# A change to a kernel

A Trainium2 kernel in Tile for eight cores. Each change is traced through the code before it is run; then its result is given, and at the end why.

## The inputs

From the reference program:

~~~python
kernel_name = 'mk_recurrent_d1_jaxref_r4_6bab86'
~~~

The reference program's inputs, by name, type and shape, before any split over the cores:

~~~text
L0_attn_x: bfloat16 [2, 2048, 256]
L0_attn_in_proj_w: bfloat16 [1024, 256]
L0_attn_conv_w: bfloat16 [512, 4]
L0_attn_conv_b: bfloat16 [512]
L0_attn_x_proj_w: bfloat16 [48, 512]
L0_attn_dt_proj_w: bfloat16 [512, 16]
L0_attn_dt_proj_b: bfloat16 [512]
L0_attn_A_log: bfloat16 [512, 16]
L0_attn_D: bfloat16 [512]
L0_attn_out_proj_w: bfloat16 [256, 512]
L0_attn_mlp_w1: bfloat16 [1024, 256]
L0_attn_mlp_w2: bfloat16 [256, 1024]
L0_ffn_gate_w: bfloat16 [256, 8]
L0_ffn_gate_b: bfloat16 [8]
L0_ffn_w1: bfloat16 [8, 256, 1024]
L0_ffn_b1: bfloat16 [8, 1024]
L0_ffn_w2: bfloat16 [8, 1024, 256]
L0_ffn_b2: bfloat16 [8, 256]
~~~

## The kernel

This version passes the check below.

~~~python
import numpy as np
import ml_dtypes
import concourse.bass as bass
from concourse import mybir
BF = mybir.dt.bfloat16
F32 = mybir.dt.float32
ACT = mybir.ActivationFunctionType
ALU = mybir.AluOpType
NJ = 4
TB = 64
TC = 512
EPS_LN = 1e-5
EPS_RMS = 1.1920929e-07
GROUPS = [list(range(8))]
def input_shard_spec():
    return {"L0_attn_A_log": (("core_b", "hbm"), None)}
def _constants():
    ident = np.eye(128)
    sel = np.zeros((128, 4, 32))
    mask = np.zeros((128, 4, 8))
    sele = np.zeros((128, 8, 128))
    for c in range(8):
        for s in range(16):
            for j in range(4):
                sel[c * 16 + s, j, c * 4 + j] = 1.0
    for d in range(128):
        m = d % 32
        mask[d, m % 4, m // 4] = -1.0
    for e in range(8):
        sele[e, e, :] = 1.0
    ones = np.ones((128, 128))
    parts = [ident, ones, sel.reshape(128, -1), mask.reshape(128, -1), sele.reshape(128, -1)]
    return np.concatenate(parts, axis=1).astype(ml_dtypes.bfloat16)
def kernel(tc, ins, outs):
    nc = tc.nc
    out = outs[0]
    g = lambda n: ins["L0_" + n]
    x_d = g("attn_x")
    pid = nc.sync.partition_id()
    V, S, G, T = nc.vector, nc.scalar, nc.gpsimd, nc.tensor
    cst_np = _constants()
    cst_d = nc.inline_tensor(cst_np, name="cst_tab")
    hm_np = np.ones((8, 24, 1), np.float32)
    hm_np[0, 0:6] = 0.0
    hm_d = nc.inline_tensor(hm_np, name="halo_tab")
    from contextlib import ExitStack
    es = ExitStack()
    with es:
        W = es.enter_context(tc.sbuf_pool(name="w", bufs=1))
        K = es.enter_context(tc.sbuf_pool(name="keep", bufs=1))
        H = es.enter_context(tc.sbuf_pool(name="head", bufs=2))
        M = es.enter_context(tc.sbuf_pool(name="scan", bufs=2))
        P = es.enter_context(tc.psum_pool(name="mm", bufs=3))
        PD = es.enter_context(tc.psum_pool(name="pd", bufs=2))
        PY = es.enter_context(tc.psum_pool(name="py", bufs=1))
        es.enter_context(tc.manual_schedule())
        def mmps(shape, dt=F32):
            return P.tile(shape, dt, name="mm", tag="mm")
        S.preload_act_table_set("natural_log_exp_and_others")
        xt = K.tile([128, NJ, 256], BF, name="xt")
        xv = x_d.rearrange("b (j u) c -> b u j c", j=NJ)
        for b in range(2):
            nc.sync.dma_start(out=xt[b * TB:(b + 1) * TB, 0:1, :], in_=xv[b, bass.ds(pid * TB, TB), 0:1, :])
        xh0 = K.tile([6, 256], BF, name="xh0")
        xhr = K.tile([18, 256], BF, name="xhr")
        off0 = (pid * TB + (TC - 3)) % TC
        for b in range(2):
            nc.sync.dma_start(out=xh0[b * 3:b * 3 + 3, :], in_=x_d[b, bass.ds(off0, 3), :])
        cst = W.tile([128, 416], BF, name="cst")
        sele_t = W.tile([128, 1024], BF, name="sele_t")
        nc.scalar.dma_start(out=cst[:], in_=cst_d[:, 0:416])
        ident = cst[:, 0:128]
        ones = cst[:, 128:256]
        sel = cst[:, 256:384].rearrange("p (j m) -> p j m", j=4)
        maskj = cst[:, 384:416]
        sele = sele_t[:].rearrange("p (e m) -> p e m", e=8)
        stage = W.tile([128, 7168], BF, name="stage", tag="stage")
        win_n = stage[:, 0:2048].rearrange("p (a b) -> p a b", a=8)
        winv = g("attn_in_proj_w").rearrange("(k p) c -> p k c", p=128)
        nc.scalar.dma_start(out=win_n[:, 0:4, :], in_=winv[:, 0:4, :])
        cw = W.tile([128, 4, 5], BF, name="cw")
        nc.gpsimd.dma_start(out=cw[:, :, 0:4], in_=g("attn_conv_w").rearrange("(k p) c -> p k c", p=128))
        nc.gpsimd.dma_start(out=cw[:, :, 4:5], in_=g("attn_conv_b").rearrange("(k p o) -> p k o", p=128, o=1))
        hmask = K.tile([6, 1], F32, name="hmask")
        nc.sync.dma_start(out=hmask[:], in_=hm_d[bass.ds(pid, 1), 0:6, :].rearrange("a p o -> (a p) o"))
        xpw_n = W.tile([48, 512], BF, name="xpw_n")
        nc.scalar.dma_start(out=xpw_n[:], in_=g("attn_x_proj_w")[:, :])
        dtw_n = W.tile([128, 4, 16], BF, name="dtw_n")
        nc.gpsimd.dma_start(out=dtw_n[:], in_=g("attn_dt_proj_w").rearrange("(k p) c -> p k c", p=128))
        dtw = W.tile([17, 512], BF, name="dtw")
        nc.gpsimd.dma_start(out=dtw[16:17, :], in_=g("attn_dt_proj_b").rearrange("(o d) -> o d", o=1))
        alog = W.tile([128, 16], BF, name="alog")
        nc.gpsimd.dma_start(out=alog[:], in_=g("attn_A_log")[:, :])
        nc.sync.dma_start(out=win_n[:, 4:8, :], in_=winv[:, 4:8, :])
        for b in range(2):
            nc.sync.dma_start(out=xt[b * TB:(b + 1) * TB, 1:NJ, :], in_=xv[b, bass.ds(pid * TB, TB), 1:NJ, :])
        for j in range(1, NJ):
            for b in range(2):
                r0 = ((j - 1) * 2 + b) * 3
                nc.sync.dma_start(out=xhr[r0:r0 + 3, :], in_=x_d[b, bass.ds(pid * TB + (j * TC - 3), 3), :])
        gww = W.tile([128, 2, 8], BF, name="gww")
        nc.gpsimd.dma_start(out=gww[:], in_=g("ffn_gate_w").rearrange("(k p) e -> p k e", p=128))
        gb = W.tile([128, 8], BF, name="gb")
        nc.gpsimd.dma_start(out=gb[:], in_=g("ffn_gate_b").rearrange("(o e) -> o e", o=1).to_broadcast([128, 8]))
        Dv = W.tile([128, 4], BF, name="Dv")
        nc.gpsimd.dma_start(out=Dv[:].unsqueeze(2), in_=g("attn_D").rearrange("(k p o) -> p k o", p=128, o=1))
        b1p = W.tile([128, 1024], BF, name="b1p")
        b2p = W.tile([128, 256], BF, name="b2p")
        V.memset(b1p[:], 0.0)
        V.memset(b2p[:], 0.0)
        nc.sync.dma_start(out=sele_t[:], in_=cst_d[:, 416:1440])
        nc.sync.dma_start(out=b1p[0:8, :], in_=g("ffn_b1")[:, :])
        nc.sync.dma_start(out=b2p[0:8, :], in_=g("ffn_b2")[:, :])
        w1, w2 = [None] * 8, [None] * 8
        def load_expert(e):
            w1[e] = W.tile([128, 2, 1024], BF, name="w1", bufs=3)
            w2[e] = W.tile([128, 8, 256], BF, name="w2", bufs=3)
            nc.sync.dma_start(out=w1[e][:], in_=g("ffn_w1")[e].rearrange("(k p) h -> p k h", p=128))
            nc.sync.dma_start(out=w2[e][:], in_=g("ffn_w2")[e].rearrange("(k p) d -> p k d", p=128))
        wo_n = stage[:, 2048:3072].rearrange("p (a b) -> p a b", a=2)
        m1_n = stage[:, 3072:5120].rearrange("p (a b) -> p a b", a=8)
        m2_n = stage[:, 5120:7168].rearrange("p (a b) -> p a b", a=2)
        def stats(src, n, mv, i):
            st = K.tile([n, 6], F32, name="st", bufs=2)
            V.bn_stats(st[0:n, :], src)
            V.bn_aggr(mv[0:n, i, :], st[0:n, :])
        def rstd(mv, rr):
            V.tensor_scalar(rr[:, :, 0], mv[:, :, 1], EPS_LN, None, ALU.add)
            V.tensor_scalar(rr[:, :, 1], mv[:, :, 1], 1.0 + EPS_RMS, EPS_RMS * EPS_LN, ALU.mult, ALU.add)
            f = rr[:].rearrange("p a b -> p (a b)")
            S.activation(f, f, ACT.Ln)
            S.activation(f, f, ACT.Exp, scale=-0.5)
        mv0 = K.tile([128, 2, 2], F32, name="mv0")
        rr0 = K.tile([128, 2, 2], F32, name="rr0")
        mvr = K.tile([128, 4, 2], F32, name="mvr")
        rrr = K.tile([128, 4, 2], F32, name="rrr")
        V.memset(mv0[:], 1.0)
        V.memset(mvr[:], 1.0)
        mean = [mv0[:, 0, 0:1]] + [mvr[:, i, 0:1] for i in range(3)]
        rs1 = [rr0[:, 0, 0:1]] + [rrr[:, i, 0:1] for i in range(3)]
        rs2 = [rr0[:, 0, 1:2]] + [rrr[:, i, 1:2] for i in range(3)]
        xr = K.tile([128, NJ, 2, 2, TB + 3], BF, name="xr")
        xn = K.tile([128, NJ, 256], BF, name="xn")
        lgr = K.tile([128, NJ, 8], F32, name="lgr")
        xnT = K.tile([128, 2, NJ, 128], BF, name="xnT")
        zs = K.tile([128, NJ, 4, 128], BF, name="zs")
        xdz = K.tile([128, NJ, 4, 128], BF, name="xdz")
        R = [None] * NJ
        winT = W.tile([128, 2, 1024], BF, name="winT")
        diag = W.tile([128, 20, 128], BF, name="diag")
        def win_half(h):
            ps = mmps([128, 2, 512], BF)
            for k in range(2):
                for m in range(4):
                    T.transpose(ps[:, k, m * 128:(m + 1) * 128], win_n[:, 4 * h + m, k * 128:(k + 1) * 128], ident)
            S.copy(winT[:, 0, h * 512:(h + 1) * 512], ps[:, 0, :])
            (V.tensor_copy if h == 0 else S.copy)(winT[:, 1, h * 512:(h + 1) * 512], ps[:, 1, :])
        def diag_part(eng, m):
            eng.tensor_tensor(
                diag[:, 5 * m:5 * m + 5, :], ident.unsqueeze(1).to_broadcast([128, 5, 128]),
                cw[:, m, :].unsqueeze(2).to_broadcast([128, 5, 128]), ALU.mult)
        stats(xt[:, 0, :], 128, mv0, 0)
        stats(xh0[:], 6, mv0, 1)
        rstd(mv0, rr0)
        V.tensor_mul(rr0[0:6, 1, 1:2], rr0[0:6, 1, 1:2], hmask[:])
        xrn = H.tile([128, 256], BF, name="xrn")
        V.tensor_scalar(xrn[:], xt[:, 0, :], mean[0], rs2[0], ALU.subtract, ALU.mult)
        xhn = K.tile([18, 256], BF, name="xhn")
        V.tensor_scalar(xhn[0:6, :], xh0[:], mv0[0:6, 1, 0:1], rr0[0:6, 1, 1:2], ALU.subtract, ALU.mult)
        win_half(0)
        ps = mmps([128, 2, 128 + 8], BF)
        for k in range(2):
            T.transpose(ps[:, k, 0:128], xrn[:, k * 128:(k + 1) * 128], ident)
            T.transpose(ps[:, k, 128:134], xhn[0:6, k * 128:(k + 1) * 128], ident[0:6, 0:6])
        for k in range(2):
            S.copy(xr[:, 0, k, :, 0:3], ps[:, k, 128:134].rearrange("p (b u) -> p b u", b=2))
        V.tensor_copy(xr[:, 0, :, :, 3:], ps[:, :, 0:128].rearrange("p k (b u) -> p k b u", b=2))
        diag_part(G, 2)
        diag_part(G, 3)
        diag_part(V, 0)
        diag_part(V, 1)
        xpd = W.tile([128, 4, 16], BF, name="xpd")
        xpB = W.tile([128, 4, 128], BF, name="xpB")
        xpC = W.tile([128, 4, 128], BF, name="xpC")
        aex = W.tile([128, 16], F32, name="aex")
        WA = W.tile([128, 4, 128], BF, name="WA")
        selF = W.tile([128, 8], F32, name="selF")
        def prep1():
            ps = mmps([128, 4, 48], BF)
            for m in range(4):
                T.transpose(ps[:, m, :], xpw_n[:, m * 128:(m + 1) * 128], ident[0:48, 0:48])
            S.copy(xpd[:], ps[:, :, 0:16])
            for t, o in ((xpB, 16), (xpC, 32)):
                (S.copy if o == 16 else V.tensor_copy)(
                    t[:].rearrange("p m (c s) -> p m c s", c=8),
                    ps[:, :, o:o + 16].unsqueeze(2).to_broadcast([128, 4, 8, 16]))
            ps = mmps([16, 512], BF)
            for m in range(4):
                T.transpose(ps[:, m * 128:(m + 1) * 128], dtw_n[:, m, :], ident)
            S.copy(dtw[0:16, :], ps[:])
        def prep1b():
            S.activation(aex[:], alog[:], ACT.Exp)
            V.tensor_tensor(
                WA[:].rearrange("p j (c s) -> p (j c) s", c=8),
                aex[:].unsqueeze(1).to_broadcast([128, 32, 16]),
                maskj.unsqueeze(2).to_broadcast([128, 32, 16]), ALU.mult)
        def sigm(pool, hps, n, tag):
            e = pool.tile([128, n], F32, name="e_" + tag)
            S.activation(e[:], hps, ACT.Exp, scale=-1.0)
            S.activation(e[:], e[:], ACT.Ln, bias=1.0)
            S.activation(e[:], e[:], ACT.Exp, scale=-1.0)
            return e
        def silu(pool, o, hps, n, tag):
            e = sigm(pool, hps, n, tag)
            V.tensor_tensor(o, hps, e[:], ALU.mult)
        def exchange(dst, src, pat, rep, stream):
            with tc.collective(replica_groups=GROUPS, shared_outs=[dst], sems=1, stream=stream) as cc:
                (recv,) = cc.sems
                kw = {"repeat": pat} if rep else {"rearrange": pat}
                inc = cc.remote_dma_broadcast_einops(dst, src, remote_sem=recv, **kw)
                cc.wait_inc(recv, inc, acquire=[dst])
        def pre_stats():
            for i in range(3):
                stats(xt[:, i + 1, :], 128, mvr, i)
            stats(xhr[:], 18, mvr, 3)
            rstd(mvr, rrr)
            V.tensor_scalar(xhn[:], xhr[:], mvr[0:18, 3, 0:1], rrr[0:18, 3, 1:2], ALU.subtract, ALU.mult)
            ps = mmps([128, 2, 32], BF)
            for k in range(2):
                T.transpose(ps[:, k, 0:18], xhn[:, k * 128:(k + 1) * 128], ident[0:18, 0:18])
            for k in range(2):
                S.copy(xr[:, 1:NJ, k, :, 0:3], ps[:, k, 0:18].rearrange("p (j b u) -> p j b u", j=3, b=2))
        def pre(j):
            src = xt[:, j, :]
            V.tensor_scalar(xn[:, j, :], src, mean[j], rs1[j], ALU.subtract, ALU.mult)
            if j > 0:
                xrn = H.tile([128, 256], BF, name="xrn")
                V.tensor_scalar(xrn[:], src, mean[j], rs2[j], ALU.subtract, ALU.mult)
            ps = mmps([128, 6, 128], BF)
            for k in range(2):
                if j > 0:
                    T.transpose(ps[:, k, :], xrn[:, k * 128:(k + 1) * 128], ident)
                T.transpose(ps[:, 2 + k, :], xn[:, j, k * 128:(k + 1) * 128], ident)
                T.transpose(ps[:, 4 + k, :], src[:, k * 128:(k + 1) * 128], ident)
            if j > 0:
                V.tensor_copy(xr[:, j, :, :, 3:], ps[:, 0:2, :].rearrange("p k (b u) -> p k b u", b=2))
            S.copy(xnT[:, :, j, :], ps[:, 2:4, :])
            xT = H.tile([128, 2, 128], BF, name="xT")
            S.copy(xT[:], ps[:, 4:6, :])
            yield
            ps = mmps([128, 8])
            for k in range(2):
                T.matmul(ps[:], xT[:, k, :], gww[:, k, :], start=k == 0, stop=k == 1)
            V.tensor_copy(lgr[:, j, :], ps[:])
            yield
        sw = W.tile([128, 8], F32, name="sw")
        gwT = W.tile([128, NJ, 128], BF, name="gwT")
        def gating():
            G.memset(gwT[:], 0.0)
            G.tensor_copy(selF[:], sele[:, :, 0])
            ps = mmps([128, 8])
            for k in range(2):
                T.matmul(ps[:], ones, gww[:, k, :], start=k == 0, stop=k == 1)
            V.tensor_copy(sw[:], ps[:])
            lg = K.tile([128, NJ, 8], F32, name="lg")
            m8 = K.tile([128, NJ, 8], F32, name="m8")
            for j in range(NJ):
                V.tensor_scalar(lg[:, j, :], sw[:], mean[j], None, ALU.mult)
                V.tensor_tensor(lg[:, j, :], lgr[:, j, :], lg[:, j, :], ALU.subtract)
                V.scalar_tensor_tensor(lg[:, j, :], lg[:, j, :], rs1[j], gb[:], ALU.mult, ALU.add)
                V.max(m8[:, j, :], lg[:, j, :])
            yield
            ex = K.tile([128, NJ, 8], F32, name="ex")
            sm = K.tile([128, NJ], F32, name="sm")
            V.tensor_tensor(ex[:], lg[:], m8[:, :, 0:1].to_broadcast([128, NJ, 8]), ALU.subtract)
            S.activation(ex[:].rearrange("p a b -> p (a b)"), ex[:].rearrange("p a b -> p (a b)"), ACT.Exp)
            yield
            V.tensor_reduce(sm[:], ex[:], mybir.AxisListType.X, ALU.add)
            V.reciprocal(sm[:], sm[:])
            gw = K.tile([128, NJ, 8], BF, name="gw")
            for j in range(NJ):
                V.scalar_tensor_tensor(ex[:, j, :], lg[:, j, :], m8[:, j, 1:2], ex[:, j, :], ALU.is_ge, ALU.mult)
                V.tensor_scalar(gw[:, j, :], ex[:, j, :], sm[:, j:j + 1], None, ALU.mult)
            yield
            ps = mmps([8, NJ, 128], BF)
            for j in range(NJ):
                T.transpose(ps[:, j, :], gw[:, j, :], ident)
            S.copy(gwT[0:8, :, :], ps[:])
            yield
        def head(j):
            first = j == 0
            xp = H.tile([128, 4, 2, TB + 3], BF, name="xp")
            for h in range(2):
                ps = mmps([128, 2, 2 * (TB + 3)])
                for mm in range(2):
                    m = 2 * h + mm
                    for k in range(2):
                        T.matmul(ps[:, mm, :], winT[:, k, m * 128:(m + 1) * 128],
                                 xr[:, j, k, :, :].rearrange("p b u -> p (b u)"), start=k == 0, stop=k == 1)
                (V.tensor_copy if first and h else S.copy)(
                    xp[:, 2 * h:2 * h + 2, :, :].rearrange("p m b u -> p m (b u)"), ps[:])
                if not first:
                    yield
            ps = mmps([128, 4, 128])
            for m in range(4):
                for k in range(4):
                    T.matmul(ps[:, m, :].rearrange("p (b u) -> p b u", b=2), diag[:, m * 5 + k, :], xp[:, m, :, k:k + TB], start=k == 0, stop=False)
                T.matmul(ps[:, m, :], diag[:, m * 5 + 4, :], ones, start=False, stop=True)
                if m == 1:
                    yield
            xc = H.tile([128, 4, 128], BF, name="xc")
            cps = ps[:].rearrange("p m t -> p (m t)")
            e = sigm(H, cps, 512, "h")
            if first:
                prep1()
            yield
            V.tensor_tensor(xc[:].rearrange("p m t -> p (m t)"), cps, e[:], ALU.mult)
            yield
            ps = mmps([128, 3, 128])
            for i, (wt, mo) in enumerate(((xpd, 16), (xpB, 128), (xpC, 128))):
                for m in range(4):
                    T.matmul(ps[0:mo, i, :], wt[:, m, :], xc[:, m, :], start=m == 0, stop=m == 3)
            dtl = H.tile([17, 128], BF, name="dtl")
            G.memset(dtl[:], 1.0)
            (V.tensor_copy if first else S.copy)(dtl[0:16, :], ps[0:16, 0, :])
            snd = H.tile([128, 2, 4, 4, TB], BF, name="snd", bufs=1)
            yield
            ps2 = mmps([128, 4, 128])
            for m in range(4):
                T.matmul(ps2[:, m, :], dtw[:, m * 128:(m + 1) * 128], dtl[:], start=True, stop=True)
            if first:
                prep1b()
            for b in range(2):
                S.copy(snd[:, b, :, 2:4, :],
                       ps[:, 1:3, b * TB:(b + 1) * TB].unsqueeze(1).to_broadcast([128, 4, 2, TB]))
            yield
            psf = ps2[:].rearrange("p m t -> p (m t)")
            av = H.tile([128, 512], F32, name="av", tag="e_h")
            S.activation(av[:], psf, ACT.Exp)
            (V if first else G).tensor_scalar(av[:], av[:], 1e15, None, ALU.min)
            yield
            S.activation(av[:], av[:], ACT.Ln, bias=1.0)
            yield
            V.tensor_tensor(snd[:, :, :, 0, :], ps2[:].rearrange("p q (b u) -> p b q u", b=2),
                            av[:].rearrange("p (q b u) -> p b q u", q=4, b=2), ALU.max)
            V.tensor_tensor(snd[:, :, :, 1, :], snd[:, :, :, 0, :], xc[:].rearrange("p q (b u) -> p b q u", b=2), ALU.mult)
            yield
            R[j] = M.tile([128, 8, 4, TB], BF, name="R", bufs=3)
            exchange(R[j][:].rearrange("p r k u -> p r (k u)"), snd[:].rearrange("p b q k u -> p (b q) (k u)"),
                     "R p S f -> S p R f", False, "a")
            yield
            ps = mmps([128, 4, 128])
            for m in range(4):
                for k in range(2):
                    T.matmul(ps[:, m, :].rearrange("p (b u) -> p b u", b=2), winT[:, k, 512 + m * 128:512 + (m + 1) * 128],
                             xr[:, j, k, :, 3:], start=k == 0, stop=k == 1)
            e = sigm(H, ps[:].rearrange("p m t -> p (m t)"), 512, "h")
            yield
            V.tensor_tensor(zs[:, j, :, :].rearrange("p m t -> p (m t)"), ps[:].rearrange("p m t -> p (m t)"), e[:], ALU.mult)
            t = H.tile([128, 4, 128], BF, name="xd", tag="xd")
            G.tensor_tensor(t[:], xc[:], Dv[:].unsqueeze(2).to_broadcast([128, 4, 128]), ALU.mult)
            yield
            G.tensor_tensor(xdz[:, j, :, :], t[:], zs[:, j, :, :], ALU.mult)
            yield
        hprev = [None] * 4
        Y = [K.tile([128, 8, TB], BF, name=f"Y{j}") for j in range(NJ)]
        NQ = 4 * NJ
        du = [None] * NJ
        DR, AT, HT = {}, {}, {}
        yps = {}
        def load_du(j):
            du[j] = M.tile([128, 512], BF, name="du")
            V.tensor_copy(du[j][:].rearrange("p (r u) -> p r u", r=8), R[j][:, :, 1, :])
        def load_dr(n):
            if n >= NQ:
                return
            j, jj = divmod(n, 4)
            if jj == 0:
                load_du(j)
            DR[n] = M.tile([128, 4, 512], BF, name="DR", bufs=5)
            for i in range(4):
                r0 = 32 * i + jj
                nc.sync.dma_start(out=DR[n][:, i, :],
                                  in_=du[j][r0:r0 + 29:4, :].unsqueeze(1).to_broadcast([8, 16, 512]))
        def bmul(n, eng):
            if n >= NQ:
                return
            j = n // 4
            v = DR[n][:].rearrange("p i (r u) -> p i r u", r=8)
            eng.tensor_tensor(v, v, R[j][:, :, 2, :].unsqueeze(1).to_broadcast([128, 4, 8, TB]), ALU.mult)
        PDT = {}
        def pdmm(n, i):
            if n >= NQ:
                return
            j, jj = divmod(n, 4)
            pd = PD.tile([128, 512], F32, name="pd")
            T.matmul(pd[:].rearrange("p (r u) -> p r u", r=8), WA[32 * i:32 * i + 32, jj, :],
                     R[j][32 * i:32 * i + 32, :, 0, :], start=True, stop=True)
            PDT[n, i] = pd
        def expo(n, i):
            if n >= NQ:
                return
            at = M.tile([128, 512], F32, name="at", bufs=8)
            S.activation(at[:], PDT.pop((n, i))[:], ACT.Exp)
            AT[n, i] = at
        def scan1(n, i):
            j, jj = divmod(n, 4)
            if i == 0:
                HT[n] = M.tile([128, 4, 512], BF, name="ht", bufs=3)
            init = 0.0 if j == 0 else hprev[jj][:, i:i + 1]
            V.tensor_tensor_scan(HT[n][:, i, :], AT.pop((n, i))[:], DR[n][:, i, :], init, ALU.mult, ALU.add)
        def vmul(n, eng):
            j, jj = divmod(n, 4)
            ht = HT[n]
            if j < NJ - 1:
                cy = M.tile([128, 4], F32, name=f"cy{jj}")
                V.tensor_copy(cy[:], ht[:, :, 511])
                hprev[jj] = cy
            v = ht[:].rearrange("p i (r u) -> p i r u", r=8)
            eng.tensor_tensor(v, v, R[j][:, :, 3, :].unsqueeze(1).to_broadcast([128, 4, 8, TB]), ALU.mult)
        def red(n):
            j, jj = divmod(n, 4)
            if jj == 0:
                yps[j] = PY.tile([128, 512], F32, name="yp")
            for i in range(4):
                T.matmul(yps[j][32 * i:32 * i + 32, :], sel[:, jj, :], HT[n][:, i, :], start=jj == 0, stop=jj == 3)
            if jj == 3:
                ys = M.tile([128, 8, TB], BF, name="ys")
                S.copy(ys[:].rearrange("p r u -> p (r u)"), yps[j][:])
                exchange(Y[j][:], ys[:], "R p S f -> S p R f", False, "b")
        woT = W.tile([128, 4, 256], BF, name="woT")
        m1T = W.tile([128, 2, 1024], BF, name="m1T")
        m2T = W.tile([128, 8, 256], BF, name="m2T")
        def load2():
            nc.sync.dma_start(out=wo_n, in_=g("attn_out_proj_w").rearrange("(k p) c -> p k c", p=128))
            nc.sync.dma_start(out=m1_n, in_=g("attn_mlp_w1").rearrange("(k p) c -> p k c", p=128))
            nc.sync.dma_start(out=m2_n, in_=g("attn_mlp_w2").rearrange("(k p) c -> p k c", p=128))
        def prep2():
            ps = mmps([128, 4, 256], BF)
            for m in range(4):
                for k in range(2):
                    T.transpose(ps[:, m, k * 128:(k + 1) * 128], wo_n[:, k, m * 128:(m + 1) * 128], ident)
            S.copy(woT[:], ps[:])
            yield
            for k in range(2):
                ps = mmps([128, 1024], BF)
                for m in range(8):
                    T.transpose(ps[:, m * 128:(m + 1) * 128], m1_n[:, m, k * 128:(k + 1) * 128], ident)
                S.copy(m1T[:, k, :], ps[:])
                yield
            for h in range(2):
                ps = mmps([128, 4, 256], BF)
                for mm in range(4):
                    m = h * 4 + mm
                    for k in range(2):
                        T.transpose(ps[:, mm, k * 128:(k + 1) * 128], m2_n[:, k, m * 128:(m + 1) * 128], ident)
                S.copy(m2T[:, h * 4:(h + 1) * 4, :], ps[:])
                yield
        gs = K.tile([128, NJ, 256], BF, name="gs")
        XG, GW = {}, {}
        def expert_prep(e):
            ps = mmps([128, 512])
            T.matmul(ps[:], sele[:, e, :], gwT[:].rearrange("p a t -> p (a t)"), start=True, stop=True)
            gr = H.tile([128, 512], BF, name="gr")
            S.copy(gr[:], ps[:])
            XG[e] = H.tile([128, 2, 512], BF, name="xg")
            G.tensor_tensor(XG[e][:], xnT[:].rearrange("p k a t -> p k (a t)"),
                            gr[:].unsqueeze(1).to_broadcast([128, 2, 512]), ALU.mult)
            GW[e] = H.tile([128, 512], BF, name="gwe")
            V.tensor_scalar(GW[e][:], gwT[:].rearrange("p a t -> p (a t)"), selF[:, e:e + 1], None, ALU.mult)
        def moe():
            acc = PY.tile([128, NJ, 256], F32, name="acc")
            expert_prep(0)
            yield
            for tt in range(NJ):
                T.matmul(acc[:, tt, :], gwT[:, tt, :], b2p[:], start=tt % 2 == 0, stop=False, skip_group_check=True)
            pend = []
            def second():
                hd, e, hb = pend.pop(0)
                for tt in range(NJ):
                    T.matmul(acc[:, tt, :], hd[:, tt * 128:(tt + 1) * 128], w2[e][:, hb, :],
                             start=False, stop=(e == 7 and hb == 7), skip_group_check=True)
                if hb == 7 and e + 3 < 8:
                    load_expert(e + 3)
            for e in range(8):
                for hb in range(8):
                    ps = mmps([128, 512])
                    T.matmul(ps[:], b1p[:, hb * 128:(hb + 1) * 128], GW[e][:], start=True, stop=False)
                    for k in range(2):
                        T.matmul(ps[:], w1[e][:, k, hb * 128:(hb + 1) * 128], XG[e][:, k, :], start=False, stop=k == 1)
                    hd = H.tile([128, 512], BF, name="hd", bufs=4)
                    S.activation(hd[:], ps[:], ACT.Relu)
                    pend.append((hd, e, hb))
                    if len(pend) > 2:
                        second()
                    if hb == 2 and e < 7:
                        expert_prep(e + 1)
                    yield
            while pend:
                second()
            yield
            for hh in range(2):
                silu(H, gs[:, 2 * hh:2 * hh + 2, :].rearrange("p a t -> p (a t)"),
                     acc[:, 2 * hh:2 * hh + 2, :].rearrange("p a t -> p (a t)"), 512, "h")
                yield
        x1s = [K.tile([128, 256], F32, name=f"x1_{j}") for j in range(NJ)]
        def tail(j):
            last = j == NJ - 1
            E1 = V if last else G
            yg = H.tile([128, 4, 2, TB], BF, name="yg")
            E1.tensor_tensor(yg[:], Y[j][:].rearrange("p (b q) u -> p q b u", b=2),
                             zs[:, j, :, :].rearrange("p q (b u) -> p q b u", b=2), ALU.mult)
            E1.tensor_tensor(yg[:].rearrange("p q b u -> p q (b u)"), yg[:].rearrange("p q b u -> p q (b u)"), xdz[:, j, :, :], ALU.add)
            yield
            ps = mmps([128, 256])
            for m in range(4):
                T.matmul(ps[:], yg[:, m, :, :].rearrange("p b u -> p (b u)"), woT[:, m, :], start=m == 0, stop=m == 3)
            x1 = x1s[j]
            V.tensor_tensor(x1[:], ps[:], xn[:, j, :], ALU.add)
            yield
            sq = H.tile([128, 256], F32, name="sq", bufs=1)
            ss = H.tile([128, 1], F32, name="ss")
            S.activation(sq[:], x1[:], ACT.Square, accum_out=ss[:])
            V.tensor_scalar(ss[:], ss[:], 1.0 / 256, EPS_RMS, ALU.mult, ALU.add)
            yield
            S.activation(ss[:], ss[:], ACT.Ln)
            S.activation(ss[:], ss[:], ACT.Exp, scale=-0.5)
            x1n = H.tile([128, 256], BF, name="x1n")
            yield
            V.tensor_scalar(x1n[:], x1[:], ss[:], None, ALU.mult)
            ps = mmps([128, 2, 128], BF)
            for k in range(2):
                T.transpose(ps[:, k, :], x1n[:, k * 128:(k + 1) * 128], ident)
            x1T = H.tile([128, 2, 128], BF, name="x1T")
            yield
            (V.tensor_copy if last else S.copy)(x1T[:], ps[:])
            hm = H.tile([128, 8, 128], BF, name="hm")
            pend = []
            for h in range(2):
                ps = mmps([128, 4, 128])
                for i in range(4):
                    m = h * 4 + i
                    for k in range(2):
                        T.matmul(ps[:, i, :], m1T[:, k, m * 128:(m + 1) * 128], x1T[:, k, :], start=k == 0, stop=k == 1)
                pf = ps[:].rearrange("p m t -> p (m t)")
                e = sigm(H, pf, 512, "h")
                yield
                V.tensor_tensor(hm[:, h * 4:(h + 1) * 4, :].rearrange("p m t -> p (m t)"), pf, e[:], ALU.mult)
                yield
            ps = mmps([128, 256])
            for m in range(8):
                T.matmul(ps[:], hm[:, m, :], m2T[:, m, :], start=m == 0, stop=m == 7)
            yield
            V.tensor_tensor(x1[:], x1[:], ps[:], ALU.add)
            yield
        def final(j0, n):
            ob = H.tile([128, n, 256], BF, name=f"ob{n}", bufs=1)
            for i in range(n):
                j = j0 + i
                x1 = x1s[j]
                E = V if n == 1 else G
                E.tensor_tensor(x1[:], x1[:], gs[:, j, :], ALU.mult)
                E.tensor_tensor(ob[:, i, :], x1[:], xt[:, j, :], ALU.add)
            og = W.tile([128, 8, n, 256], BF, name=f"og{n}", tag="stage" if n > 1 else "og1")
            exchange(og[:].rearrange("p r n c -> p r (n c)"), ob[:].rearrange("p n c -> p (n c)"), "R p f -> S p R f", True, "c")
            for i in range(n):
                j = j0 + i
                for b in range(2):
                    nc.sync.dma_start(
                        out=out[b, j * TC:(j + 1) * TC, :].rearrange("(r u) c -> u r c", r=8),
                        in_=og[b * TB:(b + 1) * TB, :, i, :])
        def run(gen):
            for _ in gen:
                pass
        hgen = head(0)
        hsteps = [0]
        for k_ in hgen:
            hsteps[0] += 1
            if R[0] is not None:
                break
        load_expert(0)
        win_half(1)
        pre_stats()
        for j in range(NJ):
            run(pre(j))
        load2()
        run(hgen)
        load_expert(1)
        run(gating())
        h1 = head(1)
        mg = moe()
        for _ in range(5):
            next(h1)
        load_dr(0)
        load_dr(1)
        for _ in range(4):
            next(h1)
        bmul(0, V)
        bmul(1, G)
        pdmm(0, 0)
        pdmm(0, 1)
        expo(0, 0)
        expo(0, 1)
        pdmm(0, 2)
        pdmm(0, 3)
        expo(0, 2)
        expo(0, 3)
        next(mg)
        load_dr(2)
        load_expert(2)
        def chain_all():
            yield from h1
            yield from head(2)
            yield from head(3)
            yield from prep2()
            for j in range(NJ - 1):
                while slot[0] < 16 * (j + 1) + 8:
                    yield
                yield from tail(j)
        slot = [0]
        ch = chain_all()
        moe_done = [0.0]
        MOE_UNITS = 64
        RATE = 1.08
        def step_chain():
            next(ch, None)
        for n in range(NQ):
            bmul(n + 2, G)
            for i in range(4):
                if i == 2:
                    load_dr(n + 3)
                if i % 2 == 0:
                    pdmm(n + 1, i)
                    pdmm(n + 1, i + 1)
                scan1(n, i)
                expo(n + 1, i)
                moe_done[0] += RATE
                while moe_done[0] >= 1:
                    moe_done[0] -= 1
                    next(mg, None)
                step_chain()
                if i == 1 and n > 0:
                    red(n - 1)
                slot[0] += 1
            vmul(n, V)
        slot[0] = 1000
        run(mg)
        red(NQ - 1)
        run(ch)
        final(0, 3)
        run(tail(3))
        final(3, 1)
~~~

## The check

Each version is built for the chip and then run in the instruction-level simulator with its race detector on. The run must end, and the outputs must be finite and agree with the reference within bounds. A version can fail by a data race, a semaphore race, a deadlock, NaN or inf, wrong values, a read of memory that it has not written, or a refusal by the build. The simulator fills memory that was never written with NaN and refuses most reads of bytes that still belong to an earlier tile. Tile gives a tile its slot at its first write; tiles of one tag take their slots in the order in which the code first writes them, while other ready work may be reordered; a deadlock over slots is found when the kernel is built. The race detector takes semaphore waits and drains, with what follows from them, as order. Queue order serves between TensorE's matmuls and transposes, except in the row-tile case below; on another engine it does not order a compute instruction's write after an earlier compute instruction's read, whatever the distance. It also counts as data races, when nothing orders them, two engines on one PSUM bank and 32-partition quadrant, reads included; two matmuls from different row tiles of one tiling mode into one bank and quadrant; and two Pool instructions in which different Q7 cores both read or both write the same 16 partitions, the cores being counted from each operand's start partition. A wait on an engine's compute instruction covers its earlier compute instructions. Most reads of SBUF or PSUM bytes last written under another tensor's name are refused, padding included.

## Change 1, to the kernel above

~~~diff
--- before.py
+++ after.py
@@ -18,7 +18,7 @@
     ident = np.eye(128)
     sel = np.zeros((128, 4, 32))
     mask = np.zeros((128, 4, 8))
-    sele = np.zeros((128, 8, 128))
+    imask = np.zeros((128, 4))
     for c in range(8):
         for s in range(16):
             for j in range(4):
@@ -26,17 +26,15 @@
     for d in range(128):
         m = d % 32
         mask[d, m % 4, m // 4] = -1.0
-    for e in range(8):
-        sele[e, e, :] = 1.0
+        imask[d, d // 32] = 1.0
     ones = np.ones((128, 128))
-    parts = [ident, ones, sel.reshape(128, -1), mask.reshape(128, -1), sele.reshape(128, -1)]
+    parts = [ident, ones, sel.reshape(128, -1), mask.reshape(128, -1), imask]
     return np.concatenate(parts, axis=1).astype(ml_dtypes.bfloat16)
 def kernel(tc, ins, outs):
     nc = tc.nc
     out = outs[0]
     g = lambda n: ins["L0_" + n]
     x_d = g("attn_x")
-    pid = nc.sync.partition_id()
     V, S, G, T = nc.vector, nc.scalar, nc.gpsimd, nc.tensor
     cst_np = _constants()
     cst_d = nc.inline_tensor(cst_np, name="cst_tab")
@@ -51,7 +49,7 @@
         H = es.enter_context(tc.sbuf_pool(name="head", bufs=2))
         M = es.enter_context(tc.sbuf_pool(name="scan", bufs=2))
         P = es.enter_context(tc.psum_pool(name="mm", bufs=3))
-        PD = es.enter_context(tc.psum_pool(name="pd", bufs=2))
+        AE = es.enter_context(tc.psum_pool(name="pe", bufs=2))
         PY = es.enter_context(tc.psum_pool(name="py", bufs=1))
         es.enter_context(tc.manual_schedule())
         def mmps(shape, dt=F32):
@@ -59,6 +57,10 @@
         S.preload_act_table_set("natural_log_exp_and_others")
         xt = K.tile([128, NJ, 256], BF, name="xt")
         xv = x_d.rearrange("b (j u) c -> b u j c", j=NJ)
+        cw = W.tile([128, 4, 5], BF, name="cw")
+        nc.sync.dma_start(out=cw[:, :, 0:4], in_=g("attn_conv_w").rearrange("(k p) c -> p k c", p=128))
+        nc.sync.dma_start(out=cw[:, :, 4:5], in_=g("attn_conv_b").rearrange("(k p o) -> p k o", p=128, o=1))
+        pid = nc.sync.partition_id()
         for b in range(2):
             nc.sync.dma_start(out=xt[b * TB:(b + 1) * TB, 0:1, :], in_=xv[b, bass.ds(pid * TB, TB), 0:1, :])
         xh0 = K.tile([6, 256], BF, name="xh0")
@@ -66,21 +68,17 @@
         off0 = (pid * TB + (TC - 3)) % TC
         for b in range(2):
             nc.sync.dma_start(out=xh0[b * 3:b * 3 + 3, :], in_=x_d[b, bass.ds(off0, 3), :])
-        cst = W.tile([128, 416], BF, name="cst")
-        sele_t = W.tile([128, 1024], BF, name="sele_t")
-        nc.scalar.dma_start(out=cst[:], in_=cst_d[:, 0:416])
+        cst = W.tile([128, 420], BF, name="cst")
+        nc.scalar.dma_start(out=cst[:], in_=cst_d[:, :])
         ident = cst[:, 0:128]
         ones = cst[:, 128:256]
         sel = cst[:, 256:384].rearrange("p (j m) -> p j m", j=4)
         maskj = cst[:, 384:416]
-        sele = sele_t[:].rearrange("p (e m) -> p e m", e=8)
+        imask = cst[:, 416:420]
         stage = W.tile([128, 7168], BF, name="stage", tag="stage")
         win_n = stage[:, 0:2048].rearrange("p (a b) -> p a b", a=8)
         winv = g("attn_in_proj_w").rearrange("(k p) c -> p k c", p=128)
         nc.scalar.dma_start(out=win_n[:, 0:4, :], in_=winv[:, 0:4, :])
-        cw = W.tile([128, 4, 5], BF, name="cw")
-        nc.gpsimd.dma_start(out=cw[:, :, 0:4], in_=g("attn_conv_w").rearrange("(k p) c -> p k c", p=128))
-        nc.gpsimd.dma_start(out=cw[:, :, 4:5], in_=g("attn_conv_b").rearrange("(k p o) -> p k o", p=128, o=1))
         hmask = K.tile([6, 1], F32, name="hmask")
         nc.sync.dma_start(out=hmask[:], in_=hm_d[bass.ds(pid, 1), 0:6, :].rearrange("a p o -> (a p) o"))
         xpw_n = W.tile([48, 512], BF, name="xpw_n")
@@ -104,12 +102,10 @@
         nc.gpsimd.dma_start(out=gb[:], in_=g("ffn_gate_b").rearrange("(o e) -> o e", o=1).to_broadcast([128, 8]))
         Dv = W.tile([128, 4], BF, name="Dv")
         nc.gpsimd.dma_start(out=Dv[:].unsqueeze(2), in_=g("attn_D").rearrange("(k p o) -> p k o", p=128, o=1))
-        b1p = W.tile([128, 1024], BF, name="b1p")
+        b1n = W.tile([64, 128], BF, name="b1n")
         b2p = W.tile([128, 256], BF, name="b2p")
-        V.memset(b1p[:], 0.0)
         V.memset(b2p[:], 0.0)
-        nc.sync.dma_start(out=sele_t[:], in_=cst_d[:, 416:1440])
-        nc.sync.dma_start(out=b1p[0:8, :], in_=g("ffn_b1")[:, :])
+        nc.sync.dma_start(out=b1n[:], in_=g("ffn_b1").rearrange("e (h p) -> (e h) p", p=128))
         nc.sync.dma_start(out=b2p[0:8, :], in_=g("ffn_b2")[:, :])
         w1, w2 = [None] * 8, [None] * 8
         def load_expert(e):
@@ -159,6 +155,10 @@
             eng.tensor_tensor(
                 diag[:, 5 * m:5 * m + 5, :], ident.unsqueeze(1).to_broadcast([128, 5, 128]),
                 cw[:, m, :].unsqueeze(2).to_broadcast([128, 5, 128]), ALU.mult)
+        diag_part(G, 2)
+        diag_part(G, 3)
+        diag_part(V, 0)
+        diag_part(V, 1)
         stats(xt[:, 0, :], 128, mv0, 0)
         stats(xh0[:], 6, mv0, 1)
         rstd(mv0, rr0)
@@ -175,16 +175,12 @@
         for k in range(2):
             S.copy(xr[:, 0, k, :, 0:3], ps[:, k, 128:134].rearrange("p (b u) -> p b u", b=2))
         V.tensor_copy(xr[:, 0, :, :, 3:], ps[:, :, 0:128].rearrange("p k (b u) -> p k b u", b=2))
-        diag_part(G, 2)
-        diag_part(G, 3)
-        diag_part(V, 0)
-        diag_part(V, 1)
         xpd = W.tile([128, 4, 16], BF, name="xpd")
         xpB = W.tile([128, 4, 128], BF, name="xpB")
         xpC = W.tile([128, 4, 128], BF, name="xpC")
         aex = W.tile([128, 16], F32, name="aex")
-        WA = W.tile([128, 4, 128], BF, name="WA")
-        selF = W.tile([128, 8], F32, name="selF")
+        acol = W.tile([128, 4, 4], F32, name="acol")
+        b1c = W.tile([128, 64], F32, name="b1c")
         def prep1():
             ps = mmps([128, 4, 48], BF)
             for m in range(4):
@@ -200,10 +196,17 @@
             S.copy(dtw[0:16, :], ps[:])
         def prep1b():
             S.activation(aex[:], alog[:], ACT.Exp)
+            WA = H.tile([128, 4, 128], F32, name="WA", tag="e_h")
             V.tensor_tensor(
                 WA[:].rearrange("p j (c s) -> p (j c) s", c=8),
                 aex[:].unsqueeze(1).to_broadcast([128, 32, 16]),
                 maskj.unsqueeze(2).to_broadcast([128, 32, 16]), ALU.mult)
+            im = W.tile([128, 4], F32, name="im")
+            V.tensor_copy(im[:], imask)
+            ps = mmps([128, 4, 4])
+            for jj in range(4):
+                T.matmul(ps[:, jj, :], WA[:, jj, :], im[:], start=True, stop=True)
+            V.tensor_copy(acol[:], ps[:])
         def sigm(pool, hps, n, tag):
             e = pool.tile([128, n], F32, name="e_" + tag)
             S.activation(e[:], hps, ACT.Exp, scale=-1.0)
@@ -255,9 +258,12 @@
             yield
         sw = W.tile([128, 8], F32, name="sw")
         gwT = W.tile([128, NJ, 128], BF, name="gwT")
+        gw = K.tile([128, NJ, 8], BF, name="gw")
         def gating():
             G.memset(gwT[:], 0.0)
-            G.tensor_copy(selF[:], sele[:, :, 0])
+            ps = mmps([128, 64], BF)
+            T.transpose(ps[:], b1n[:], ident[0:64, 0:64])
+            S.copy(b1c[:], ps[:])
             ps = mmps([128, 8])
             for k in range(2):
                 T.matmul(ps[:], ones, gww[:, k, :], start=k == 0, stop=k == 1)
@@ -277,7 +283,6 @@
             yield
             V.tensor_reduce(sm[:], ex[:], mybir.AxisListType.X, ALU.add)
             V.reciprocal(sm[:], sm[:])
-            gw = K.tile([128, NJ, 8], BF, name="gw")
             for j in range(NJ):
                 V.scalar_tensor_tensor(ex[:, j, :], lg[:, j, :], m8[:, j, 1:2], ex[:, j, :], ALU.is_ge, ALU.mult)
                 V.tensor_scalar(gw[:, j, :], ex[:, j, :], sm[:, j:j + 1], None, ALU.mult)
@@ -369,46 +374,38 @@
         DR, AT, HT = {}, {}, {}
         yps = {}
         def load_du(j):
-            du[j] = M.tile([128, 512], BF, name="du")
-            V.tensor_copy(du[j][:].rearrange("p (r u) -> p r u", r=8), R[j][:, :, 1, :])
+            du[j] = M.tile([128, 2, 512], BF, name="du")
+            V.tensor_copy(du[j][:].rearrange("p k (r u) -> p k r u", r=8),
+                          R[j][:, :, 0:2, :].rearrange("p r k u -> p k r u"))
         def load_dr(n):
             if n >= NQ:
                 return
             j, jj = divmod(n, 4)
             if jj == 0:
                 load_du(j)
-            DR[n] = M.tile([128, 4, 512], BF, name="DR", bufs=5)
+            DR[n] = M.tile([128, 4, 2, 512], BF, name="DR", bufs=4)
             for i in range(4):
                 r0 = 32 * i + jj
-                nc.sync.dma_start(out=DR[n][:, i, :],
-                                  in_=du[j][r0:r0 + 29:4, :].unsqueeze(1).to_broadcast([8, 16, 512]))
+                nc.sync.dma_start(out=DR[n][:, i, :, :],
+                                  in_=du[j][r0:r0 + 29:4, :, :].unsqueeze(1).to_broadcast([8, 16, 2, 512]))
         def bmul(n, eng):
             if n >= NQ:
                 return
             j = n // 4
-            v = DR[n][:].rearrange("p i (r u) -> p i r u", r=8)
+            v = DR[n][:, :, 1, :].rearrange("p i (r u) -> p i r u", r=8)
             eng.tensor_tensor(v, v, R[j][:, :, 2, :].unsqueeze(1).to_broadcast([128, 4, 8, TB]), ALU.mult)
-        PDT = {}
-        def pdmm(n, i):
-            if n >= NQ:
-                return
-            j, jj = divmod(n, 4)
-            pd = PD.tile([128, 512], F32, name="pd")
-            T.matmul(pd[:].rearrange("p (r u) -> p r u", r=8), WA[32 * i:32 * i + 32, jj, :],
-                     R[j][32 * i:32 * i + 32, :, 0, :], start=True, stop=True)
-            PDT[n, i] = pd
         def expo(n, i):
             if n >= NQ:
                 return
-            at = M.tile([128, 512], F32, name="at", bufs=8)
-            S.activation(at[:], PDT.pop((n, i))[:], ACT.Exp)
+            at = M.tile([128, 512], F32, name="at", bufs=5)
+            S.activation(at[:], DR[n][:, i, 0, :], ACT.Exp, scale=acol[:, n % 4, i:i + 1])
             AT[n, i] = at
         def scan1(n, i):
             j, jj = divmod(n, 4)
             if i == 0:
                 HT[n] = M.tile([128, 4, 512], BF, name="ht", bufs=3)
             init = 0.0 if j == 0 else hprev[jj][:, i:i + 1]
-            V.tensor_tensor_scan(HT[n][:, i, :], AT.pop((n, i))[:], DR[n][:, i, :], init, ALU.mult, ALU.add)
+            V.tensor_tensor_scan(HT[n][:, i, :], AT.pop((n, i))[:], DR[n][:, i, 1, :], init, ALU.mult, ALU.add)
         def vmul(n, eng):
             j, jj = divmod(n, 4)
             ht = HT[n]
@@ -457,47 +454,50 @@
                 S.copy(m2T[:, h * 4:(h + 1) * 4, :], ps[:])
                 yield
         gs = K.tile([128, NJ, 256], BF, name="gs")
-        XG, GW = {}, {}
-        def expert_prep(e):
-            ps = mmps([128, 512])
-            T.matmul(ps[:], sele[:, e, :], gwT[:].rearrange("p a t -> p (a t)"), start=True, stop=True)
-            gr = H.tile([128, 512], BF, name="gr")
-            S.copy(gr[:], ps[:])
-            XG[e] = H.tile([128, 2, 512], BF, name="xg")
-            G.tensor_tensor(XG[e][:], xnT[:].rearrange("p k a t -> p k (a t)"),
-                            gr[:].unsqueeze(1).to_broadcast([128, 2, 512]), ALU.mult)
-            GW[e] = H.tile([128, 512], BF, name="gwe")
-            V.tensor_scalar(GW[e][:], gwT[:].rearrange("p a t -> p (a t)"), selF[:, e:e + 1], None, ALU.mult)
         def moe():
             acc = PY.tile([128, NJ, 256], F32, name="acc")
-            expert_prep(0)
-            yield
             for tt in range(NJ):
                 T.matmul(acc[:, tt, :], gwT[:, tt, :], b2p[:], start=tt % 2 == 0, stop=False, skip_group_check=True)
-            pend = []
+            pend, cur, mix = [], [None, None], []
             def second():
                 hd, e, hb = pend.pop(0)
+                if hb == 0:
+                    for p in range(2):
+                        cur[p] = AE.tile([128, 2, 256], F32, name="ae")
                 for tt in range(NJ):
-                    T.matmul(acc[:, tt, :], hd[:, tt * 128:(tt + 1) * 128], w2[e][:, hb, :],
-                             start=False, stop=(e == 7 and hb == 7), skip_group_check=True)
-                if hb == 7 and e + 3 < 8:
-                    load_expert(e + 3)
+                    T.matmul(cur[tt // 2][:, tt % 2, :], hd[:, tt * 128:(tt + 1) * 128], w2[e][:, hb, :],
+                             start=hb == 0 and tt % 2 == 0, stop=hb == 7, skip_group_check=True)
+                if hb == 7:
+                    dg = H.tile([128, NJ, 128], BF, name="dg")
+                    G.tensor_tensor(dg[:], ident.unsqueeze(1).to_broadcast([128, NJ, 128]),
+                                    gw[:, :, e:e + 1].to_broadcast([128, NJ, 128]), ALU.mult)
+                    oe = H.tile([128, NJ, 256], BF, name="oe")
+                    for p in range(2):
+                        S.copy(oe[:, 2 * p:2 * p + 2, :], cur[p][:])
+                    mix.append((dg, oe, e))
+                    if e + 3 < 8:
+                        load_expert(e + 3)
+            def mixin():
+                dg, oe, e = mix.pop(0)
+                for tt in range(NJ):
+                    T.matmul(acc[:, tt, :], dg[:, tt, :], oe[:, tt, :], start=False, stop=e == 7, skip_group_check=True)
             for e in range(8):
                 for hb in range(8):
                     ps = mmps([128, 512])
-                    T.matmul(ps[:], b1p[:, hb * 128:(hb + 1) * 128], GW[e][:], start=True, stop=False)
                     for k in range(2):
-                        T.matmul(ps[:], w1[e][:, k, hb * 128:(hb + 1) * 128], XG[e][:, k, :], start=False, stop=k == 1)
+                        T.matmul(ps[:], w1[e][:, k, hb * 128:(hb + 1) * 128],
+                                 xnT[:, k, :, :].rearrange("p a t -> p (a t)"), start=k == 0, stop=k == 1)
                     hd = H.tile([128, 512], BF, name="hd", bufs=4)
-                    S.activation(hd[:], ps[:], ACT.Relu)
+                    S.activation(hd[:], ps[:], ACT.Relu, bias=b1c[:, e * 8 + hb:e * 8 + hb + 1])
                     pend.append((hd, e, hb))
                     if len(pend) > 2:
                         second()
-                    if hb == 2 and e < 7:
-                        expert_prep(e + 1)
+                    if hb == 5 and mix:
+                        mixin()
                     yield
             while pend:
                 second()
+            mixin()
             yield
             for hh in range(2):
                 silu(H, gs[:, 2 * hh:2 * hh + 2, :].rearrange("p a t -> p (a t)"),
@@ -573,80 +573,71 @@
             for _ in gen:
                 pass
         hgen = head(0)
-        hsteps = [0]
-        for k_ in hgen:
-            hsteps[0] += 1
+        for _ in hgen:
             if R[0] is not None:
                 break
-        load_expert(0)
         win_half(1)
         pre_stats()
-        for j in range(NJ):
-            run(pre(j))
-        load2()
-        run(hgen)
-        load_expert(1)
-        run(gating())
+        run(pre(1))
         h1 = head(1)
-        mg = moe()
-        for _ in range(5):
-            next(h1)
+        next(h1)
         load_dr(0)
+        load_expert(0)
         load_dr(1)
-        for _ in range(4):
-            next(h1)
+        next(h1)
+        run(pre(0))
+        run(pre(2))
+        next(h1)
+        run(pre(3))
+        for i in range(4):
+            expo(0, i)
         bmul(0, V)
         bmul(1, G)
-        pdmm(0, 0)
-        pdmm(0, 1)
-        expo(0, 0)
-        expo(0, 1)
-        pdmm(0, 2)
-        pdmm(0, 3)
-        expo(0, 2)
-        expo(0, 3)
-        next(mg)
         load_dr(2)
+        load_expert(1)
+        load2()
         load_expert(2)
-        def chain_all():
+        def chain_a():
             yield from h1
             yield from head(2)
             yield from head(3)
-            yield from prep2()
             for j in range(NJ - 1):
                 while slot[0] < 16 * (j + 1) + 8:
                     yield
                 yield from tail(j)
-        slot = [0]
-        ch = chain_all()
-        moe_done = [0.0]
-        MOE_UNITS = 64
-        RATE = 1.08
-        def step_chain():
-            next(ch, None)
+        mg = moe()
+        def chain_b():
+            yield from gating()
+            moe_on[0] = True
+            yield from hgen
+            yield from prep2()
+        slot, moe_on, credit = [0], [False], [0.0]
+        ca, cb = chain_a(), chain_b()
+        RATE = 1.2
         for n in range(NQ):
             bmul(n + 2, G)
             for i in range(4):
                 if i == 2:
                     load_dr(n + 3)
-                if i % 2 == 0:
-                    pdmm(n + 1, i)
-                    pdmm(n + 1, i + 1)
                 scan1(n, i)
                 expo(n + 1, i)
-                moe_done[0] += RATE
-                while moe_done[0] >= 1:
-                    moe_done[0] -= 1
+                if moe_on[0]:
+                    credit[0] += RATE
+                while credit[0] >= 1:
+                    credit[0] -= 1
                     next(mg, None)
-                step_chain()
+                next(ca, None)
+                if slot[0] < 8:
+                    next(ca, None)
+                next(cb, None)
                 if i == 1 and n > 0:
                     red(n - 1)
                 slot[0] += 1
             vmul(n, V)
         slot[0] = 1000
+        red(NQ - 1)
         run(mg)
-        red(NQ - 1)
-        run(ch)
+        run(ca)
         final(0, 3)
         run(tail(3))
         final(3, 1)
~~~

### Trace

1. Inventory, in diff order.
- Constants: `sele` goes and `imask` [128,4] comes; the table is 128+128+128+32+4 = 420 columns.
- `pid` moves below two `cw` DMAs, which go from the Pool queue to sync. Pool "pd" becomes "pe" (PSUM, 2 bufs).
- `cst` is [128,420]; `sele_t` is gone. `b1p` becomes `b1n` [64,128].
- `diag_part` calls move up.
- `WA` becomes F32 under tag "e_h". New `im`, `acol`, `b1c`. `selF` goes; `gw` is hoisted.
- `du` doubles, `DR` doubles with bufs 4, `at` bufs 5, `pdmm` is removed.
- The MoE now uses `ae` accumulators, `dg`, `oe` and `mixin`.
- The driver order is rewritten as chains a and b.

2. Constants. `imask = cst[:, 416:420]` reads the last four of 420 columns, and `cst[:]` is loaded whole. `sele` and `selF` have no remaining reader. All early tables keep their columns.

3. Do the moved reads precede their writers? `diag_part` reads `ident` and `cw`, both filled by DMAs issued above it; `diag` and `cw` exist by then. `pid` is obtained before its first use, in `xv[b, bass.ds(pid * TB, TB)...]`. The added DMAs are plain bf16 copies, legal on the sync queue.

4. Decay constants. `WA[d,jj,c*16+s]` is nonzero where d%32 = 4c+jj. The matmul against `im` gives acol[c*16+s, jj, i] = -exp(A_log[32i+4c+jj, s]). The DR rows are `r0:r0+29:4` with r0 = 32i+jj, each repeated 16 times, so partition c*16+s holds channel 32i+4c+jj. That matches. Both operands are F32. Four starts share one bank but write disjoint columns, and each is a complete one-matmul group; the Trainium skill's PSUM page says a first matmul clears bits, not data. `acol` is F32 [P,1] as scale, a form ScalarE accepts.

5. Could `prep1b` run out of "mm" slots? At that step of head(0), the three-part `ps` (read afterwards by the `snd` copies), `ps2` and the new [128,4,4] tile are live: three of 3. No fourth is written before `V.tensor_copy(acol[:], ps[:])`. On "e_h", the order is e (consumed by xc), WA, av: two slots suffice.

6. Broadcast load. `du` is [128,2,512] with k = dt, dt*x. The DMA moves [8,16,2,512] into `DR[n][:, i, :, :]`, 128 rows of 1024 contiguous elements. `bmul` and `scan1` use plane 1, `expo` plane 0. Four DR slots: at n, i=2, `load_dr(n+3)` needs the slot of n-1, whose last reader `scan1(n-1,3)` is already coded; n=0 takes the fourth free slot, n=1 takes DR[0]'s, n=12 takes DR[11]'s. `at`: four before the loop, then `scan1(n,i)` pops before `expo(n+1,i)` writes: five suffice.

7. Is R[j] set when `load_dr(4j)` runs? A later head yields 14 times and exchanges on its 11th next. h1 gets 3 before the loop and two per slot in slots 0-7, so R[1] is set in slot 3; `load_dr(4)` runs in slot 6. head(2)'s 11th is chain call 22, slot 13, against `load_dr(8)` in slot 22. head(3)'s is call 36, slot 27, against slot 38. R has 3 bufs; R[3] reuses R[0], last read by `vmul(3)` in slot 15. No inversion.

8. Suspended head(0). Its remainder runs in chain b: gating takes nexts 1-4, and hgen 5-7, so slots 4-6. It reads its `xc` in slot 5. The `xc` ring has 2 slots, and head(2) writes its own on its fifth next, call 16, slot 7. The read is earlier. Its `ps` and `e` are held from slot 4 to 5; meanwhile h1's last step writes no "mm" or "e_h" tile, head(2)'s first one copies its `ps` at once, and one MoE unit is transient. No slot starvation there. prep2 ends near slot 11; tail(0) starts in slot 31.

9. PSUM space: mm 3, ae 2, yp 1, acc 2 banks ([128,4,256] F32 is 4 KiB): 8 of 8.

10. MoE arithmetic. Two columns halves share each ae bank: `start=hb == 0 and tt % 2 == 0` clears the bank; tt=1 then finds clear bits and overwrites; later hb adds. acc does likewise with b2. The expert's hb=7 pops at hb=1 of e+1, `S.copy` reads both ae tiles before... the order needs care: the next expert's hb=0 pops at its hb=2, after those copies. `mixin` at hb=5 takes one entry; at the end e=7 pops in `while pend`, then one `mixin`. Eight entries, eight mixes.

11. Math: dg is diag(gw), so `dg.T @ oe` scales rows by the gate; scaling after Relu equals the former scaling before, as gates are not negative. `b1c[:, e*8+hb]` matches the "(e h)" rows of `b1n` after the transpose. w1[e+3] replaces w1[e] after its last read.

12. "e_h" at the end. RATE 1.2 with float residue gives 65 MoE calls through slot 59 and two in slot 60, both silu steps. A tail `e` held across that would leave them one of the two "e_h" slots. None is held.

13. SBUF bytes per partition, each tile rounded up to 32.
- W: cst 864, stage 14336, w1+w2 24576, winT 4096, diag 5120, woT/m1T/m2T 10240, og1 4096, the rest 6784: 70112.
- K: 29088.
- H: 38592, dg 2048 and oe 4096 included.
- M: R 12288, du 4096, DR 32768, at 10240, ht 12288, cy 256, ys 2048: 73984.
Total 211776 against about 208 KiB (about 212,800): about 1,000 to spare. The growth over the passing code is 1632.

14. Engine rules. `dg` is made on Pool from SBUF operands. Pool accesses start at partition 0 in the new instructions, so core and partition match. ae is written by TensorE and read by ScalarE as tracked tiles. The transposes of `b1n` use K=64 into a private tile.

15. Weighing. All operands are written earlier in code order, rings advance in order, and the values match the old formula. The riskiest access is the doubled `DR` ring at four slots in a nearly full SBUF; the read of `DR[n][:, i, 1, :]` in `scan1` before `load_dr(n+4)`, with about 1,000 bytes left, closes it. Residual doubt is unseen builder reserve. A pass is the forecast.

Verdict before the run: it passes the check (chance of passing: 82 in 100).

### Result

The version passed the check.

## Why change 1 passed

A near version read memory that it had not written, or went out of bounds:

~~~text
concourse.bass_interp.WorkerFailure: Worker process crashed during simulation: 1 (exit code 1), 2 (exit code 1), 3 (exit code 1), 4 (exit code 1), 5 (exit code 1), 6 (exit code 1), 7 (exit code 1), 8 (exit code 1)
Worker 1 raised RuntimeError: Attempt to read data for sbuf tensor lgr_172 (id: 28) accessed memory that's uninitialized
(The other workers' errors are in this exception's `raised`, and on stderr.)
~~~

From that version to this one:

~~~diff
--- before.py
+++ after.py
@@ -586,4 +586,5 @@
         load_dr(1)
         next(h1)
+        run(pre(0))
         run(pre(2))
         next(h1)
~~~

The easiest place to break is the split of the loop `for j in range(NJ): run(pre(j))` into four separate calls.

`gating()` still reads all four planes of `lgr`, in `V.tensor_tensor(lg[:, j, :], lgr[:, j, :], lg[:, j, :], ALU.subtract)` with j = 0 to 3. The only writer of plane j is `V.tensor_copy(lgr[:, j, :], ps[:])` in `pre(j)`. This version calls `run(pre(1))`, `run(pre(0))`, `run(pre(2))` and `run(pre(3))` before the loop. The first `next(cb, None)`, which starts `gating()`, comes inside it.

`pre(0)` is the easy call to lose. `head(0)` does not need it, because `xr[:, 0, ...]` is filled inline and `pre` does so only under `if j > 0:`. Yet `pre(0)` alone writes plane 0 of `lgr`, `xn` and `xnT`.

The near version lacks exactly `run(pre(0))`, and its worker 1 stops on uninitialized data of `lgr_172`; the other workers' errors are not printed. The message gives no plane or instruction; plane 0 follows from the one differing line. `xnT[:, :, 0, :]` (MoE) and `xn[:, 0, :]` (`tail(0)`) would be unwritten too; no run shows those reads.

The rule, that most reads of never-written bytes are refused, a `V.tensor_tensor` input's among them, is the check's. The other risks, the four-slot `DR` ring and 211776 of about 212,800 SBUF bytes, hold on recount.

On a chip. No chip run of this version is shown, and a pass in the simulator leaves that open.

The trace in hindsight. The forecast was right. The weak point is step 15: "All operands are written earlier in code order" rests on no step for `lgr`, `xn` or `xnT`. No step lists the four `pre` calls or compares them with the loop they replace, so the line that the near version lacks went unexamined.

Steps 6, 7 and 13 carried the forecast. Recounted, `R[1]`, `R[2]` and `R[3]` are set in slots 3, 13 and 27, ahead of the loads in slots 6, 22 and 38. The space total is 211776 bytes, about 1,000 below the limit, and the growth is 1632. The pass settles the open doubt about a builder reserve for this build.

To carry over. When a driver change splits a loop of per-index preparation calls into separate reordered ones, check that each index is still called and that each plane a later step reads is written before it, including an index whose main consumer is fed by another path.
